# A change to a kernel

A Trainium2 kernel in raw Bass. Each change is traced through the code before it is run; then its result is given, and at the end why.

## The inputs

From the reference program:

~~~python
kernel_name = 'mk_hybrid_d1_jaxref_r8_8c02e3'
~~~

The reference program's inputs, by name, type and shape:

~~~text
L0_attn_a_x: float32 [8, 512, 128]
L0_attn_a_W_qkv: float32 [128, 384]
L0_attn_a_W_out: float32 [128, 128]
L0_attn_b_w_qkv: float32 [384, 128]
L0_attn_b_w_ky: float32 [128, 128]
L0_attn_b_w_proj: float32 [128, 128]
L0_ffn_sg_w: float32 [256, 128]
L0_ffn_su_w: float32 [256, 128]
L0_ffn_sd_w: float32 [128, 256]
L0_ffn_router_w: float32 [8, 128]
L0_ffn_routing_bias: float32 [8]
L0_ffn_wg: float32 [8, 256, 128]
L0_ffn_wu: float32 [8, 256, 128]
L0_ffn_wd: float32 [8, 128, 256]
~~~

## The kernel

This version passes the check below. Parts that the changes do not touch are left out, as marked.

~~~python
from contextlib import ExitStack
import numpy as np
import concourse.bass as bass
from concourse import mybir
F32 = mybir.dt.float32
F32R = mybir.dt.float32r
I32 = mybir.dt.int32
ALU = mybir.AluOpType
ACT = mybir.ActivationFunctionType
AX = mybir.AxisListType
B, T, D = 8, 512, 128
H, HD = 16, 8
TT = T // 128
# ... lines 14 to 25 left out
CHUNKS_1, CHUNKS_2 = (4, 4), (3, 3, 2)
MOST = TT * max(*CHUNKS_1, *CHUNKS_2)
# ... lines 28 to 52 left out
    tables["before"] = np.tile(np.tril(np.ones((ROUTED, ROUTED)), -1).reshape(1, -1), (128, 1))
# ... lines 54 to 63 left out
def build(nc, x_in, ins, out):
    ctx = ExitStack()
    with ctx:
        def sb(name, shape, dtype=F32):
            return ctx.enter_context(nc.sbuf_tensor(name, shape, dtype))
        def sem(name):
            return ctx.enter_context(nc.semaphore(name))
# ... lines 71 to 73 left out
        x_res = sb("x_res", [128, (B + 2) * TT * D])
        const = {k: sb(k, [128, w], F32R if k == "earlier" else F32) for k, w in CONSTANTS.items() if not k.startswith("rope")}
        w = {k: sb(k, [128, n]) for k, n in WEIGHTS.items()}
        ident = const["identity"]
        stats = sb("stats", [128, TT, 6])
        mean_var = sb("mean_var", [128, TT, 2])
        var_eps = sb("var_eps", [128, TT])
        neg_half = sb("neg_half", [128, TT])
        rstd = sb("rstd", [128, TT])
        x_hat = sb("x_hat", [128, TT, D])
        xT = sb("xT", [128, T])
# ... lines 85 to 87 left out
        def signals(engine, prefix, passed=1.0, **steps):
            made = [(sem(f"{prefix}_{name}"), k) for name, k in steps.items()]
# ... lines 90 to 94 left out
        stacks = sb("stacks", [128, 4 * GROUPS * T], F32R)
        ring_a = sb("ring_a", [128, 12 * T])
        ring_b = sb("ring_b", [128, 12 * T])
        r_rows = sb("r_rows", [128, 8 * T])
        values = sb("values", [128, 2, TT, H, OW])
        eps_once, eps_twice = sb("eps_once", [128, 1]), sb("eps_twice", [128, 1])
        kv_bd = ring_b[:, 8 * T:8 * T + D + H]
        oT = sb("oT", [128, T])
        o_tok = sb("o_tok", [128, TT, D])
# ... lines 104 to 107 left out
        loaded_x = [sem(f"loaded_x{n}") for n in range(4)]
        loaded_first, loaded = sem("loaded_first"), sem("loaded")
        setup, set_zero, set_values = sem("setup"), sem("set_zero"), sem("set_values")
# ... lines 111 to 113 left out
        class Norm:
            def __init__(self, name, used, used_count, used_before=0):
# ... lines 116 to 121 left out
                self.go = sem(f"{name}_go")
# ... lines 123 to 205 left out
        def a_tensor_step(pe, b):
# ... lines 207 to 214 left out
            if 1 <= b - AHEAD - 1 <= ffn_1.early:
                ffn_1.tensor_logits(pe, b - AHEAD - 1)
# ... lines 217 to 223 left out
            if b == 8:
                ffn_1.tensor_ranks(pe, 0)
            if b < B:
                a_project_q(pe, b + 1)
            if 1 <= b - AHEAD <= ffn_1.early:
                ffn_1.turn(pe, b - AHEAD)
# ... lines 230 to 274 left out
        def a_vector_step(v, b):
            if 1 <= b - AHEAD <= ffn_1.early:
                ffn_1.vector_bias(v, b - AHEAD)
# ... lines 278 to 284 left out
            if 1 <= b - AHEAD - 1 <= ffn_1.early:
                ffn_1.vector_logits_of(v, b - AHEAD - 1)
# ... lines 287 to 290 left out
            if b == 7:
                ffn_1.vector_first(v, 0)
            if b == 8:
                ffn_1.vector_gates(v, 0)
                ffn_1.vector_pages(v, 0)
                ffn_1.vector_rows(v, 0)
# ... lines 297 to 300 left out
            if 1 <= b - AHEAD <= ffn_1.early:
                ffn_1.vector_low(v, b - AHEAD)
# ... lines 303 to 306 left out
            if 1 <= b - AHEAD + 1 <= ffn_1.early:
                ffn_1.vector_stats(v, b - AHEAD + 1)
            if b == 7:
                ffn_1.vector_second(v, 0)
            if b == 8:
                ffn_1.vector_stats(v, ffn_1.first_late)
                ffn_1.vector_experts(v, 0)
# ... lines 314 to 329 left out
        def a_scalar_step(a, b):
# ... lines 331 to 336 left out
            if 1 <= b - AHEAD <= ffn_1.early:
                ffn_1.scalar_hat(a, b - AHEAD)
            if b <= B:
                a_exponential(a, b, 1)
            if b == 7:
                ffn_1.scalar_exp(a, 0)
            if 1 <= b - AHEAD <= ffn_1.early:
                ffn_1.scalar_parts(a, b - AHEAD)
            if b > 1:
                a_copy_output(a, b)
            if b < B:
                a_exponential(a, b + 1, 0)
        def attn_a_scalar(a):
            na.scalar_copy(a, 1, 7)
            a_exponential(a, 1, 0)
            for b in A_STEPS:
                a_scalar_step(a, b)
        def attn_a_pool(p):
            na.pool_rstd(p, 1)
            nc.gpsimd.memset(x_res[:, B * TT * D:], 0.0).then_inc(set_zero, 1)
            na.pool_rstd(p, 2)
            for b in range(1, B + 1):
                if b + 2 <= B:
                    na.pool_rstd(p, b + 2)
                if 1 <= b - AHEAD + 1 <= ffn_1.early:
                    ffn_1.pool_rstd(p, b - AHEAD + 1)
                if b == 4:
                    p.wait_ge(loaded, 16 * len(rest_loads))
                    nc.gpsimd.tensor_copy(const["earlier"][:], earlier_room).then_inc(split_low, 1)
                if b in (5, 6):
                    g = b - 5
                    whole, high, low = w["w_expert"][:, g * INNER:(g + 1) * INNER], w_shared[:, g, 0, :], w_shared[:, g, 1, :]
                    nc.gpsimd.tensor_copy(high, whole).then_inc(split_high, 1)
                    p.wait_ge(split_high, g + 1)
                    nc.gpsimd.tensor_tensor(low, whole, high.bitcast(F32), ALU.subtract).then_inc(split_low, 1)
# ... lines 372 to 377 stand in the diff
        w_shared = sb("w_shared", [128, 2, 2, INNER], F32R)
        x_rows = r_rows[:].rearrange("p (r t n) -> p r t n", r=B, t=TT)
        fetched = r_rows[:].rearrange("p (r a t n) -> p r a t n", r=4, a=2, t=TT)
        slot_rows = ring_a[:, 0:4 * T].rearrange("p (r s n) -> p r s n", r=4, s=4)
        x_turned = ring_a[:, 4 * T:6 * T].rearrange("p (r n) -> p r n", r=2)
        y_out = sb("y_out", [128, 2, 4, 128])
        silu_out = ring_b[:, 0:2 * T].rearrange("p (r n) -> p r n", r=2)
        hidden = ring_b[:, 4 * T:12 * T].rearrange("p (r n) -> p r n", r=8)
        hidden_turned = ring_b[:, 2 * T:4 * T].rearrange("p (r n) -> p r n", r=2)
        parts = sb("parts", [128, 2, 2, T], F32R)
        f_stats, f_mean_var = sb("f_stats", [128, TT, 6]), sb("f_mean_var", [128, TT, 2])
        f_var_eps, f_rstd, f_nbias, nbias = (sb(k, [128, TT]) for k in ("f_var_eps", "f_rstd", "f_nbias", "nbias"))
        chosen = sb("chosen", [128, MOST * ROUTED], F32R)
        rows_of = sb("rows_of", [128, 2, B * TT], I32)
        gate = sb("gate", [128, 2, B * TT])
        table = sb("table", [1, 2, PAGES], I32)
        by_expert = lambda ap: ap.rearrange("p (t e) -> p t e", e=ROUTED)
        logit_room, passed_room = spare(ROUTED * B * TT), spare(ROUTED * MOST)
        work_room = spare(5 * ROUTED * MOST)
        route_room, picked_room = work_room[:, 0:3 * ROUTED * MOST], work_room[:, 3 * ROUTED * MOST:]
        reached = work_room[0:1, 0:PAGES * ROUTED].rearrange("p (s e) -> p s e", s=PAGES)
        best_room, choice_room = spare(6 * MOST), spare(2 * ROUTED * MOST)
        above_room, place_room, row_f_room = spare(ROUTED * MOST), spare(ROUTED * MOST), spare(2 * MOST)
        sums_room = picked_room[:, 0:2 * ROUTED * ROUTED].rearrange("p (f a e) -> p f a e", f=2, a=ROUTED)
        pages_new, pages_before, pages_end = (spare(2 * ROUTED).rearrange("p (f e) -> p f e", f=2) for _ in range(3))
        over, ahead, limit, room_left, next_row, next_free, opened = (spare(ROUTED) for _ in range(7))
        page_expert, passed_all = spare(PAGES)[0:1], spare(PAGES)[0:1]
        PRODUCTS = ((0, 0), (0, 1), (1, 0))
        CHOSEN, GATED = 14, 18
        PAGED = {"first": 29, "middle": 25, "last": 25}
        RANKS_READ = {"first": 33, "middle": 36, "last": 28}
        ROWS = {"first": 37, "middle": 32, "last": 32}
        SOON_TABLE = 45
        LINKS = {"first": 49, "middle": 42, "last": 38}
        LEAD_STEPS = 12
        SCALAR_LEAD = {1: -11, 2: -10, 4: -7, 6: -6, 8: -5, 10: -4, 11: -1}
        VECTOR_LEAD = {0: -12, 5: -3, 6: -6, 8: -5, 9: -2, 10: -4}
        TENSOR_LEAD = {3: -8, 5: -7, 7: -6, 9: -5}
        class NothingFollows:
            takes_rest = False
            def tensor_step(self, pe, n):
                pass
            def scalar_step(self, a, n):
                pass
            def vector_step(self, v, n):
                pass
            def pool_step(self, p, n):
                pass
        rows_back = [sem(f"rows_back{k}") for k in range(4)]
        x_loaded = [sem(f"x_loaded{k}") for k in range(4)]
        y_stored = [sem(f"y_stored{k}") for k in range(2)]
        class Experts:
            def __init__(self, name, previous, chunks, shared_first, shared_after, adds_after, led=False):
                self.previous, self.led, self.chunks = previous, led, chunks
                self.shared_first, self.shared_after, self.adds_after = shared_first, shared_after, adds_after
                self.following = NothingFollows()
                self.all_pairs, self.all_quads = (PAGES + 1) // 2, (PAGES + 3) // 4
# ... lines 435 to 440 stand in the diff
                (self.turned, self.logits, self.ranks, self.gate_up, self.quad_turned, self.h_turned, self.down,
                 self.shared_y) = (sem(f"{name}_{k}") for k in (
                     "turned", "logits", "ranks", "gate_up", "quad_turned", "h_turned", "down", "shared_y"))
                (self.hat, self.xT_ready, self.x_high, self.exp_ready, self.silu, self.quad_copied, self.h_copied,
                 self.quad_out) = (sem(f"{name}_{k}") for k in (
                     "hat", "xT_ready", "x_high", "exp_ready", "silu", "quad_copied", "h_copied", "quad_out"))
                (self.stats_done, self.mean_done, self.var_ready, self.bias_ready, self.x_low, self.logit_ready, self.chain,
                 self.hidden, self.shared_x, self.first_x, self.x) = (sem(f"{name}_{k}") for k in (
                     "stats_done", "mean_done", "var_ready", "bias_ready", "x_low", "logit_ready", "chain", "hidden",
                     "shared_x", "first_x", "x"))
                self.rstd_ready, self.sent_soon, self.sent = (sem(f"{name}_{k}") for k in ("rstd_ready", "sent_soon", "sent"))
                self.quads_earlier = previous.all_quads if led else 0
                self.batches_earlier = B if led else 0
                self.columns = {}
                self.items, self.down_bank, self.turn_bank_order = self.orders()
            def orders(self):
                items = [("shared", b, c) for b in self.shared_first for c in range(IC)]
                down = [("shared", b) for b in self.shared_first]
                late_turn = lambda n: [("turn", self.batch_turned(n))] if self.first_late <= self.batch_turned(n) <= B else []
                turns = [user for n in range(self.offset) for user in late_turn(n)] + [("quad", 0)]
                for j in range(self.all_pairs):
                    items.append(("pair", j))
                    if j > 1 and j % 2 == 0:
                        down.append(("quad", j // 2 - 1))
                    if j % 2 == 0 and j // 2 + 1 < self.all_quads:
                        turns.append(("quad", j // 2 + 1))
                    for b in self.shared_after.get(j, ()):
                        items += [("shared", b, c) for c in range(IC)]
                        down.append(("shared", b))
                    turns += late_turn(j + self.offset)
                down.append(("quad", self.all_quads - 1))
                return items, down, turns
            def batch_turned(self, n):
                return n + self.first_late - 1
            def wait_batch(self, eng, b):
                eng.wait_ge(self.x, b)
            def first_of(self, c):
                return 1 + sum(self.chunks[:c])
            def last_of(self, c):
                return sum(self.chunks[:c + 1])
            def chunk_ending(self, b):
                return [c for c in range(len(self.chunks)) if b <= self.last_of(c)][0]
            def tiles(self, c):
                return TT * self.chunks[c]
            def own(self, c):
                return slice((self.first_of(c) - 1) * TT, self.last_of(c) * TT)
            def kind(self, c):
                return "first" if c == 0 else "last" if c == len(self.chunks) - 1 else "middle"
# ... lines 489 to 492 left out
            def turn_room(self, b):
                return bank((0 if self.led else 4) if self.is_early(b) else 6)
            def logit_bank(self, b):
                return psum[:, (1 if self.led else 4) if self.is_early(b) else 7, 0:TT * ROUTED]
            def rank_room(self, c, first, last):
                return psum[:, 7 if c == len(self.chunks) - 1 else 4, (MOST + first) * ROUTED:(MOST + last) * ROUTED]
            def parts_of(self, b):
                at = 2 * T * (b - 1)
                if self.led and b in (5, 6):
                    return parts[:, b - 5]
                if self.led and b > 6:
                    at = 2 * T * (b - 3)
                return stacks[:, at:at + 2 * T].rearrange("p (a n) -> p a n", a=2)
            def turned_x(self, b):
                return x_rows[:, B - 1].rearrange("p t n -> p (t n)") if not self.led and self.is_early(b) else xT[:]
# ... lines 508 to 523 left out
            def wait_down_bank(self, pe, user):
                at = self.down_bank.index(user)
                if at == 0:
                    c = len(self.chunks) - 2
# ... lines 528 to 544 left out
            def turn(self, pe, b):
                pe.wait_ge(self.hat, TT * b)
                if self.is_early(b):
                    if b > 1:
                        pe.wait_ge(self.x_low, b - 1)
                        if not self.led:
# ... lines 551 to 556 left out
            def tensor_logits(self, pe, b):
                pe.wait_ge(loaded, 16 * len(rest_loads))
                pe.wait_ge(self.xT_ready, b)
                if not self.led and self.is_early(b):
# ... lines 561 to 567 left out
            def tensor_ranks(self, pe, c):
                pe.wait_ge(self.chain, self.chain_at(c, CHOSEN))
                pe.wait_ge(split_low, 1)
                earlier, ones = const["earlier"][:, 0:128], const["earlier"][:, 128:256]
                some = lambda first, last: chosen[:, first * ROUTED:last * ROUTED]
                gt = self.tiles(c)
                nc.tensor.matmul(self.rank_room(c, 0, gt), earlier, some(0, gt), start=True, stop=False, skip_group_check=True)
                for n in range(1, gt + 1):
                    mm = nc.tensor.matmul(self.rank_room(c, n, gt + 1), ones, some(0, gt + 1 - n), start=False, stop=n == gt,
                                          skip_group_check=True)
                mm.then_inc(self.ranks, 1)
            def shared_gate_up(self, pe, b, c):
# ... lines 580 to 584 left out
                elif k == 0 and self.led:
                    last = len(self.chunks) - 2
# ... lines 587 to 610 left out
            def pair_gate_up(self, pe, j):
# ... lines 612 to 616 left out
                if n == self.quads_soon:
                    pe.wait_ge(self.chain, self.chain_at(len(self.chunks) - 1, LINKS["last"]))
# ... lines 619 to 628 left out
            def pair_turn(self, pe, j):
                k = self.items.index(("pair", j))
                if j == 0:
                    self.previous.wait_done(pe)
# ... lines 633 to 637 left out
                        mm = nc.tensor.transpose(bank(5)[:, at:at + 128], hidden[:, k % 8, at:at + 128], ident[:])
                mm.then_inc(self.h_turned, 1)
            def pair_down(self, pe, j):
                pe.wait_ge(self.h_copied, j + 1)
                if j % 2 == 0:
                    self.wait_down_bank(pe, ("quad", j // 2))
                for m, i in enumerate(self.pair_slots(j)):
                    for c in range(IC):
                        at = (m * IC + c) * 128
                        mm = nc.tensor.matmul(tiles(bank(4))[:, i % 4, :], hidden_turned[:, j % 2, at:at + 128],
                                              w["w_expert"][:, bass.ds(self.columns[j][m] + (2 * INNER + c * D), D)],
                                              start=c == 0, stop=c == IC - 1)
                mm.then_inc(self.down, 1)
            def tensor_shared(self, pe, b):
                self.shared_gate_up(pe, b, 0)
                self.shared_gate_up(pe, b, 1)
                self.shared_down(pe, b)
            def lead_turn(self, pe, k):
                if 1 <= k - 1 <= self.early:
                    self.turn(pe, k - 1)
                if k in (9, 14):
                    self.tensor_ranks(pe, (9, 14).index(k))
            def lead_tensor(self, pe, k):
                if 1 <= k - 2 <= self.early:
                    self.tensor_logits(pe, k - 2)
                if k - 17 in self.shared_first:
                    self.tensor_shared(pe, k - 17)
            def late_tensor(self, pe, n):
                if self.first_late <= n + self.first_late - 2 <= B:
                    self.tensor_logits(pe, n + self.first_late - 2)
                if self.first_late <= self.batch_turned(n) <= B:
                    self.turn(pe, self.batch_turned(n))
            def tensor(self, pe):
                if self.led:
                    self.previous.wait_done(pe)
# ... lines 673 to 678 stand in the diff
                        self.late_tensor(pe, n)
                    self.shared_down(pe, self.shared_first[-1])
                self.quad_turn(pe, 0)
                for j in range(self.all_pairs):
                    self.pair_gate_up(pe, j)
                    if j + self.offset == self.scored + 1:
                        self.tensor_ranks(pe, len(self.chunks) - 1)
                    if j > 0:
                        self.pair_turn(pe, j - 1)
                    if j > 1:
                        self.pair_down(pe, j - 2)
                    if j % 2 == 0 and j // 2 + 1 < self.all_quads:
                        self.quad_turn(pe, j // 2 + 1)
                    for b in self.shared_after.get(j, ()):
                        self.tensor_shared(pe, b)
                    self.late_tensor(pe, j + self.offset)
                    if j - self.lead_from in TENSOR_LEAD:
                        self.following.tensor_step(pe, TENSOR_LEAD[j - self.lead_from])
                self.pair_down(pe, self.all_pairs - 2)
                self.pair_turn(pe, self.all_pairs - 1)
                self.pair_down(pe, self.all_pairs - 1)
                for n in range(self.all_pairs - self.lead_from, LEAD_STEPS):
                    if n in TENSOR_LEAD:
                        self.following.tensor_step(pe, TENSOR_LEAD[n])
            def scalar_hat(self, a, b):
                a.wait_ge(self.bias_ready, b)
                for t in range(TT):
                    nc.scalar.activation(x_rows[:, b - 1, t, :], xs(b, t), ACT.Identity, bias=f_nbias[:, t:t + 1],
                                         scale=f_rstd[:, t:t + 1]).then_inc(self.hat, 1)
            def scalar_parts(self, a, b):
                a.wait_ge(self.turned, b)
                a.wait_ge(self.logits, b - 1)
                nc.scalar.copy(self.turned_x(b), self.turn_room(b)).then_inc(self.xT_ready, 1)
                if self.led and b in (5, 6):
                    self.previous.wait_parts_stored(a)
                nc.scalar.copy(self.parts_of(b)[:, 0, :], self.turn_room(b)).then_inc(self.x_high, 1)
            def scalar_exp(self, a, c):
                first, last = self.first_of(c) - 1, self.last_of(c)
# ... lines 717 to 761 left out
            def lead_scalar(self, a, k):
# ... lines 763 to 768 left out
                if k - 17 in self.shared_first:
                    self.scalar_shared(a, k - 17)
            def late_scalar(self, a, n):
                if n == self.scored:
                    self.scalar_exp(a, len(self.chunks) - 1)
                if self.first_late + n <= B:
                    self.scalar_hat(a, self.first_late + n)
                if self.first_late <= self.batch_turned(n) <= B:
                    self.scalar_parts(a, self.batch_turned(n))
            def scalar(self, a):
                if not self.led:
                    for n, b in enumerate(self.shared_first):
                        self.scalar_shared(a, b)
                        self.late_scalar(a, n)
                self.quad_copy(a, 0)
                for j in range(self.all_pairs):
                    self.pair_silu(a, j)
                    if j > 0:
                        self.pair_copy(a, j - 1)
                    if j % 2 == 0 and j // 2 + 1 < self.all_quads:
                        self.quad_copy(a, j // 2 + 1)
                    if j % 2 == 1 and j > 2:
                        self.quad_evict(a, (j - 3) // 2)
                    if j % 2 == 0 and j > 3:
                        self.quad_store(a, (j - 4) // 2)
                    for b in self.shared_after.get(j, ()):
                        self.scalar_shared(a, b)
                    self.late_scalar(a, j + self.offset)
                    if j - self.lead_from in SCALAR_LEAD:
                        self.following.scalar_step(a, SCALAR_LEAD[j - self.lead_from])
                self.pair_copy(a, self.all_pairs - 1)
                self.quad_store(a, self.all_quads - 2)
                self.quad_evict(a, self.all_quads - 1)
                self.quad_store(a, self.all_quads - 1)
                for n in range(self.all_pairs - self.lead_from, LEAD_STEPS):
                    if n in SCALAR_LEAD:
                        self.following.scalar_step(a, SCALAR_LEAD[n])
            def pool_rstd(self, p, b):
                p.wait_ge(self.var_ready, b)
                nc.gpsimd.tensor_tensor(f_rstd[:], f_var_eps[:], neg_half[:], ALU.pow).then_inc(self.rstd_ready, 1)
            def send(self, p, c, first=0, last=None):
                if first == 0:
                    p.wait_ge(self.chain, self.chain_at(c, ROWS[self.kind(c)]))
                    if c == 0:
                        p.wait_ge(x_zeroed, 16)
                gt, at = self.tiles(c), self.own(c).start
                for k in range(first, 2 * gt if last is None else min(last, 2 * gt)):
                    n, t = divmod(k, gt)
# ... lines 817 to 822 stand in the diff
                    out=fetched[:, b % 4, n, t, :], out_offset=None,
                    in_=y_sorted[0:pages_of(self.last_of(self.chunk_ending(b))) * 128, :],
                    in_offset=bass.IndirectOffsetOnAxis(ap=rows_of[:, n, at:at + 1], axis=0)
                    ).then_inc(rows_back[b % 4], 16)
            def wait_fetch(self, p, b):
                c = self.chunk_ending(b)
# ... lines 829 to 835 stand in the diff
                if b > 4:
                    p.wait_ge(self.x, b - 4)
            def fetch(self, p, b):
                self.wait_fetch(p, b)
# ... lines 840 to 847 stand in the diff
                    self.wait_fetch(p, b)
                self.fetch_tile(p, b, k // TT, k % TT)
            def lead_pool(self, p, k):
                if 1 <= k + 1 <= self.early:
                    self.pool_rstd(p, k + 1)
                if k == 15:
                    self.pool_rstd(p, self.first_late)
                if 11 <= k < 19:
                    self.send(p, 0, 3 * (k - 11), 3 * (k - 10))
                if 19 <= k:
                    self.send(p, 1, 3 * (k - 19), 3 * (k - 18))
            def pool(self, p):
                if self.led:
                    self.send(p, 1, 3 * (2 * DUS + 3 - 19))
# ... lines 862 to 868 stand in the diff
                    nc.gpsimd.memset(values[:], 0.0).then_inc(set_values, 1)
# ... lines 870 to 876 stand in the diff
                    sp.wait_ge(a_feat, 2 * (B + 1))
                for n in range(self.all_quads):
                    first, many = self.quad_slots(n)
                    if n == 0:
                        sp.wait_ge(self.sent_soon, 16 * 2 * self.tiles(0))
                    if n == self.quads_soon:
                        sp.wait_ge(self.sent, 16 * 2 * (TT * B - self.tiles(0)))
                    if n > 3:
                        sp.wait_ge(self.quad_turned, n - 3)
                    sp.dma_start(slot_rows[:, n % 4, 0:many, :],
                                 x_sorted[first * 128:(first + many) * 128, :].rearrange("(s p) d -> p s d", p=128)
                                 ).then_inc(x_loaded[n % 4], 16)
            def vector_stats(self, v, b):
                self.previous.wait_batch(v, b)
                for t in range(TT):
                    nc.vector.bn_stats(f_stats[:, t, :], xs(b, t)).then_inc(self.stats_done, 1)
                v.wait_ge(self.stats_done, TT * b)
                v.wait_ge(self.hat, TT * (b - 1))
                for t in range(TT):
                    nc.vector.bn_aggr(f_mean_var[:, t, :], f_stats[:, t, :]).then_inc(self.mean_done, 1)
                v.wait_ge(self.mean_done, TT * b)
                nc.vector.tensor_scalar(f_var_eps[:], f_mean_var[:, :, 1], LN_EPS, None, ALU.add).then_inc(self.var_ready, 1)
            def vector_bias(self, v, b):
                v.wait_ge(self.rstd_ready, b)
                nc.vector.scalar_tensor_tensor(f_nbias[:], f_mean_var[:, :, 0], -1.0, f_rstd[:], ALU.mult, ALU.mult
                                               ).then_inc(self.bias_ready, 1)
            def vector_low(self, v, b):
                v.wait_ge(self.x_high, b)
                part = self.parts_of(b)
                nc.vector.tensor_tensor(part[:, 1, :], self.turn_room(b), part[:, 0, :].bitcast(F32), ALU.subtract
                                        ).then_inc(self.x_low, 1)
            def rooms(self, c):
                gt = self.tiles(c)
                of = lambda room, n, k: room[:, n * MOST * k:n * MOST * k + gt * k]
                route = [by_expert(of(route_room, n, ROUTED)) for n in range(3)]
# ... lines 912 to 1114 left out
            def add_routed(self, v, b):
                v.wait_ge(rows_back[b % 4], 16 * 2 * TT * ((self.batches_earlier + b - 1) // 4 + 1))
                v.wait_ge(self.shared_x, self.shared_count(b))
                for n in range(2):
                    for t in range(TT):
                        at = (b - 1) * TT + t
                        ins = nc.vector.scalar_tensor_tensor(xs(b, t), fetched[:, b % 4, n, t, :], gate[:, n, at:at + 1],
                                                             xs(b, t), ALU.mult, ALU.add)
                        if n == 0:
                            ins.then_inc(self.first_x, 1)
                    if n == 0:
                        v.wait_ge(self.first_x, TT * b)
                ins.then_inc(self.x, 1)
            def lead_vector(self, v, k):
# ... lines 1129 to 1145 left out
                if k == 14:
                    self.vector_stats(v, self.first_late)
                if k in (11, 16):
                    self.vector_experts(v, (11, 16).index(k))
                if k - 17 in self.shared_first:
                    self.vector_shared(v, k - 17)
            def late_logits(self, v, n):
                b = n + self.first_late - 3
                if self.first_late <= b <= B:
                    self.vector_logits_of(v, b)
            def late_vector(self, v, n):
                last = len(self.chunks) - 1
                if self.first_late <= self.batch_turned(n) <= B:
                    self.vector_low(v, self.batch_turned(n))
                if self.first_late + n + 1 <= B:
                    self.vector_stats(v, self.first_late + n + 1)
                if n == self.scored:
                    self.vector_first(v, last)
                    self.vector_second(v, last)
                if n == self.scored + 1:
# ... lines 1166 to 1168 left out
                if n == self.scored + 2:
                    self.vector_experts(v, last)
            def vector(self, v):
                late = self.first_late
                if not self.led:
                    for n, b in enumerate(self.shared_first):
# ... lines 1175 to 1182 left out
                    self.add_shared(v, self.shared_first[-1])
                for j in range(self.all_pairs):
# ... lines 1185 to 1190 left out
                    for b in self.shared_after.get(j, ()):
# ... lines 1192 to 1194 left out
                    for b in self.adds_after.get(j, ()):
                        self.add_routed(v, b)
# ... lines 1197 to 1201 left out
                if not self.following.takes_rest:
                    for b in range(1, B + 1):
                        if not any(b in some for some in self.adds_after.values()):
                            self.add_routed(v, b)
# ... lines 1206 to 1222 left out
        v_tok = sb("v_tok", [128, 2, TT, D])
        delta = sb("delta", [128, T])
# ... lines 1225 to 1254 left out
        class LogAttention:
            takes_rest = True
            def __init__(self, previous):
                self.previous, self.following = previous, None
                self.all_quads = previous.all_quads
                self.made, self.a_score, self.sums, self.b_score, self.weighted = (
                    sem(f"b_{k}") for k in ("made", "a_score", "sums", "b_score", "weighted"))
                (self.hat, self.xT_ready, self.v_tok, self.high, self.exp, self.ln, self.agg_read, self.r_ready, self.delta_link,
                 self.d_log, self.d_ready) = (sem(f"b_{k}") for k in (
                     "hat", "xT_ready", "v_tok", "high", "exp", "ln", "agg_read", "r_ready", "delta_link", "d_log", "d_ready"))
                (self.stats_done, self.mean_done, self.var_ready, self.bias_ready, self.low, self.clip, self.abs,
                 self.q_ready, self.v_ready, self.corrected, self.emptied, self.o_ready, self.x) = (sem(f"b_{k}") for k in (
                     "stats_done", "mean_done", "var_ready", "bias_ready", "low", "clip", "abs", "q_ready", "v_ready",
                     "corrected", "emptied", "o_ready", "x"))
                self.rstd_ready, self.mask_a, self.mask_b = (sem(f"b_{k}") for k in ("rstd_ready", "mask_a", "mask_b"))
                self.stored = sem("b_stored")
                self.loaded_a = [sem(f"b_loaded_a{k}") for k in range(2)]
                self.loaded_b = [sem(f"b_loaded_b{k}") for k in range(2)]
# ... lines 1273 to 1514 left out
            def vector_stats(self, v, b):
                self.previous.wait_batch(v, b + 1)
# ... lines 1517 to 1574 left out
                nc.vector.tensor_tensor(oT[:], bank(5), delta_v, ALU.add).then_inc(self.emptied, 1)
            def divide(self, v, b):
                v.wait_ge(self.d_ready, b + 1)
                v.wait_ge(self.emptied, 2 * b + 2)
                nc.vector.tensor_tensor(oT[:], oT[:], d_buf[:], ALU.mult).then_inc(self.o_ready, 1)
            def add_output(self, v, b):
                self.wait_made(v, "y", b)
                nc.vector.tensor_tensor(xs(b + 1, 0, TT), bank(7), xs(b + 1, 0, TT), ALU.add).then_inc(self.x, 1)
            def vector_step(self, v, n):
                (a, i), m = divmod(n, DUS), n - DUS - LAG
                in_a, in_b = 0 <= n < STEPS_A, 0 <= m < STEPS_A
                if i == 8 and 0 <= a - 2 < B:
                    self.empty(v, a - 2)
                if in_b:
                    self.abs_scores(v, m, 0)
                if 0 <= n - 1 < STEPS_A:
                    self.clip_exps(v, n - 1, 1)
                if in_b:
                    self.abs_scores(v, m, 1)
                if i == 8 and 0 <= a < B:
                    self.copy_values(v, a)
                if i == 2 and 0 <= a - 1 < B:
                    self.split_low(v, "qr", a - 1)
                if i == 2 and 0 <= a - 3 < B:
                    self.add_output(v, a - 3)
                if i in (4, 5, 6) and 0 <= a + 1 < B:
                    self.split_low(v, ("q", "ky", "k")[i - 4], a + 1)
                if i == 8 and 0 <= a + 2 < B:
                    self.vector_bias(v, a + 2)
                if in_a:
                    self.clip_exps(v, n, 0)
                if i == 1 and 0 <= a - 1 < B:
                    self.scale_q(v, a - 1)
                if i == 7 and 0 <= a + 2 < B:
                    self.vector_stats(v, a + 2)
                if i == 9 and 0 <= a - 2 < B:
# ... lines 1611 to 1618 stand in the diff
                for n in range(STEPS_A + 2 * DUS + 3):
                    self.vector_step(v, n)
            def mask(self, p, room, i):
                columns = [column for _, kb, column, q0, _ in PIECES[i] if q0 == kb * 128]
                if columns == [0, 256]:
                    parts_of = [bass.AP(room.tensor, room.offset, [room.ap[0], [256, 8], [1, 128]])]
                else:
                    parts_of = [bass.AP(room.tensor, room.offset + c, [room.ap[0], [T, 4], [1, 128]]) for c in columns]
                for part in parts_of:
                    ins = nc.gpsimd.affine_select(out=part, in_=part, pattern=[[0, part.ap[1][1]], [1, 128]],
                                                  compare_op=ALU.is_ge, fill=0.0, base=0, channel_multiplier=-1)
                return ins
            def pool_step(self, p, n):
                (a, i), m = divmod(n, DUS), n - DUS - LAG
                if i == 8 and 0 <= a + 2 < B:
                    p.wait_ge(self.var_ready, a + 3)
                    nc.gpsimd.tensor_tensor(rstd[:], var_eps[:], neg_half[:], ALU.pow).then_inc(self.rstd_ready, 1)
                if 0 <= m - 1 < STEPS_A:
                    p.wait_ge(self.ln, 2 * m)
                    self.mask(p, ring[:, (m - 1) % RING], (m - 1) % DUS).then_inc(self.mask_b, 1)
                if 0 <= n - 1 < STEPS_A:
                    p.wait_ge(self.clip, 2 * n)
                    self.mask(p, exps[:, (n - 1) % RING], (n - 1) % DUS).then_inc(self.mask_a, 1)
                if n >= 1:
                    self.previous.late_fetch(p, n - 1)
                if 0 <= n - STEPS_A:
                    self.following.lead_pool(p, n - STEPS_A)
            def pool(self, p):
                for n in range(STEPS_A + 2 * DUS + 3):
                    self.pool_step(p, n)
            def store_split(self, sp, name, b):
                u = SPLITS.index((name, b))
                sp.wait_ge(self.low, u + 1)
                sp.wait_ge(self.stored, 64 * u)
                into = dram_stack[name][b % 3].rearrange("(g r d) n -> r g d n", r=PARTS, d=HD)
# ... lines 1654 to 1661 left out
                if b > 0:
                    sp.wait_ge(self.a_score, 2 * (DUS * (b - 1) + 5 * (p + 1)))
                for s in (2 * p, 2 * p + 1):
                    self.load_stack(sp, "q", b, s, self.loaded_a[p])
                    self.load_stack(sp, "ky", b, s, self.loaded_a[p])
            def wait_b_read(self, sp, b, p):
                if b > 0:
                    sp.wait_ge(self.abs, 2 * (DUS * (b - 1) + 5 * (p + 1)))
            def sync(self, sp):
                for a in range(-1, B + 1):
                    b = a - 1
                    if 0 <= a < B:
                        self.load_a(sp, a, 1)
                    if b >= 0:
                        self.wait_b_read(sp, b, 0)
                        sp.wait_ge(self.stored, 64 * (SPLITS.index(("k", b)) + 1))
                        for s in range(2):
                            self.load_stack(sp, "k", b, s, self.loaded_b[0])
                        self.store_split(sp, "qr", b)
                        sp.wait_ge(self.stored, 64 * (SPLITS.index(("qr", b)) + 1))
                        for s in range(2):
                            self.load_stack(sp, "qr", b, s, self.loaded_b[0])
                    if a + 1 < B:
                        self.store_split(sp, "q", a + 1)
                        self.store_split(sp, "ky", a + 1)
                        sp.wait_ge(self.stored, 64 * (SPLITS.index(("ky", a + 1)) + 1))
                        self.load_a(sp, a + 1, 0)
                        self.store_split(sp, "k", a + 1)
                    if b >= 0:
                        self.wait_b_read(sp, b, 1)
                        for s in range(2, 4):
                            self.load_stack(sp, "k", b, s, self.loaded_b[1])
                            self.load_stack(sp, "qr", b, s, self.loaded_b[1])
        class AttentionDone:
            def wait_batch(self, eng, b):
# ... lines 1697 to 1708 stand in the diff
        @block.sync
        def _(s):
            def load(name, signal):
                dst = {"rope_q": ring_b[:, 0:2 * T], "rope_k": ring_b[:, 2 * T:2 * T + 2 * TT * D],
                       "earlier": earlier_room}.get(name)
                if dst is None:
                    dst = (const[name] if name in const else w[name])[:]
                s.dma_start(dst, ins[name]).then_inc(signal, 16)
            for n in range(B):
                if n == 1:
                    for name in first_loads:
                        load(name, loaded_first)
                s.dma_start(tiles(x_res[:, n * TT * D:(n + 1) * TT * D]),
                            x_in[n * T:(n + 1) * T, :].rearrange("(t p) d -> p t d", p=128)
                            ).then_inc(loaded_x[min(n, 3)], 16)
            for name in rest_loads:
                load(name, loaded)
            s.wait_ge(set_zero, 1)
            zeros = x_res[:, B * TT * D:B * TT * D + D].unsqueeze(1).broadcast_to([128, PAGES, D])
            s.dma_start(x_sorted.rearrange("(s p) d -> p s d", p=128), zeros).then_inc(x_zeroed, 16)
            ffn_1.sync(s)
            log_attn.sync(s)
            ffn_2.sync(s)
            for b in range(1, B + 1):
                target = out[(b - 1) * T:b * T, :].rearrange("(t p) d -> p t d", p=128)
                ffn_2.wait_batch(s, b)
                s.dma_start(target, tiles(xs(b, 0, TT))).then_inc(stored, 16)
            s.wait_ge(stored, 16 * B)
        @block.gpsimd
        def _(p):
            start(p, "pool")
            nc.gpsimd.memset(neg_half[:], -0.5).then_inc(setup, 1)
            nc.gpsimd.memset(v_ones[:, :, :, D:D + 1], 1.0).then_inc(setup, 1)
            nc.gpsimd.memset(eps_once[:], EPS).then_inc(setup, 1)
            nc.gpsimd.memset(eps_twice[:], 2 * EPS).then_inc(setup, 1)
            p.wait_ge(setup, SETUP)
            attn_a_pool(p)
            ffn_1.pool(p)
# ... lines 1747 to 1749 left out
        def _(v):
            start(v, "vector")
            attn_a_vector(v)
            ffn_1.vector(v)
# ... lines 1754 to 1756 left out
        def _(a):
# ... lines 1758 to 1760 left out
            ffn_1.scalar(a)
# ... lines 1762 to 1764 left out
        def _(pe):
# ... lines 1766 to 1770 left out
            ffn_1.tensor(pe)
# ... lines 1772 to 1808 left out
~~~

## The check

Each version is built for the chip and then run in the instruction-level simulator with its race detector on. The run must end, and the outputs must be finite and agree with the reference within bounds. A version can fail by a data race, a semaphore race, a deadlock, NaN or inf, wrong values, a read of memory that it has not written, or a refusal by the build. The simulator fills memory that was never written with NaN and refuses most reads of bytes that still belong to an earlier tile.

## Change 1, to the kernel above

~~~diff
--- before.py
+++ after.py
@@ -372,6 +372,11 @@
             ffn_1.send(p, 0, 0, 20)
             ffn_1.pool_rstd(p, ffn_1.first_late)
             ffn_1.send(p, 0, 20)
+        pause_room, paused, pauses = sb("pause_room", [128, 384]), sem("paused"), [0]
+        def pause(p):
+            pauses[0] += 1
+            nc.gpsimd.memset(pause_room[:], 0.0).then_inc(paused, 1)
+            p.wait_ge(paused, pauses[0])
         split_high, split_low, x_zeroed = sem("split_high"), sem("split_low"), sem("x_zeroed")
         x_sorted = nc.dram_tensor("x_sorted", (PAGES * 128, D), F32, kind="Internal").ap()
         y_sorted = nc.dram_tensor("y_sorted", (PAGES * 128, D), F32, kind="Internal").ap()
@@ -435,6 +440,7 @@
                 self.early = B - chunks[-1]
                 self.first_late = self.early + 1
                 self.quads_soon = (2 * chunks[0] * TT - ROUTED + 1) // 4
+                self.first_in_rest = 7 if led else 4
                 self.offset = 0 if led else len(shared_first)
                 self.scored = B - self.first_late + 3
                 self.lead_from = self.all_pairs - 9
@@ -673,6 +679,8 @@
                 else:
                     for n, b in enumerate(self.shared_first):
                         self.shared_gate_up(pe, b, 0)
+                        if n == self.scored + 1:
+                            self.tensor_ranks(pe, len(self.chunks) - 1)
                         if n > 0:
                             self.shared_down(pe, b - 1)
                         self.shared_gate_up(pe, b, 1)
@@ -817,6 +825,7 @@
                     nc.gpsimd.indirect_dma_start(
                         out=x_sorted, out_offset=bass.IndirectOffsetOnAxis(ap=rows_of[:, n, at + t:at + t + 1], axis=0),
                         in_=x_rows[:, (at + t) // TT, t % TT, :], in_offset=None).then_inc(self.sent_soon if c == 0 else self.sent, 16)
+                    pause(p)
             def fetch_tile(self, p, b, n, t):
                 at = (b - 1) * TT + t
                 nc.gpsimd.indirect_dma_start(
@@ -829,7 +838,7 @@
                 if b == 1:
                     p.wait_ge(self.sent_soon, 16 * 2 * self.tiles(0))
                     p.wait_ge(self.sent, 16 * 2 * (TT * B - self.tiles(0)))
-                if b == self.first_of(c):
+                if b in (self.first_of(c), self.first_in_rest):
                     quads = self.quads_earlier + (pages_of(self.last_of(c)) + 3) // 4
                     for k in range(2):
                         p.wait_ge(y_stored[k], 16 * ((quads + 1 - k) // 2))
@@ -840,8 +849,10 @@
                 for n in range(2):
                     for t in range(TT):
                         self.fetch_tile(p, b, n, t)
+                        if b <= 4:
+                            pause(p)
             def late_fetch(self, p, k):
-                b, k = self.first_late + k // (2 * TT), k % (2 * TT)
+                b, k = self.first_in_rest + k // (2 * TT), k % (2 * TT)
                 if b > B:
                     return
                 if k == 0:
@@ -862,7 +873,7 @@
                 for b in range(self.first_late + 1, B + 1):
                     self.pool_rstd(p, b)
                 self.send(p, len(self.chunks) - 1)
-                for b in range(1, self.first_late):
+                for b in range(1, self.first_in_rest):
                     self.fetch(p, b)
                 if self.following.takes_rest:
                     p.wait_ge(a_sum, B + 1)
@@ -870,7 +881,7 @@
                     self.following.pool_step(p, -12)
                     self.following.pool_step(p, -2)
                 else:
-                    for b in range(self.first_late, B + 1):
+                    for b in range(self.first_in_rest, B + 1):
                         self.fetch(p, b)
             def sync(self, sp):
                 if not self.led:
@@ -1611,8 +1622,8 @@
                     self.divide(v, a - 2)
                 if i == 9 and 0 <= a - 1 < B:
                     self.correct(v, a - 1)
-                if i == 0 and self.previous.first_late <= self.previous.first_late - 1 + a <= B:
-                    self.previous.add_routed(v, self.previous.first_late - 1 + a)
+                if i == 0 and self.previous.first_in_rest <= self.previous.first_in_rest - 1 + a <= B:
+                    self.previous.add_routed(v, self.previous.first_in_rest - 1 + a)
                 if 0 <= n - STEPS_A:
                     self.following.lead_vector(v, n - STEPS_A)
             def vector(self, v):
@@ -1697,12 +1708,12 @@
                 eng.wait_ge(a_x, b + 1)
             def wait_done(self, eng):
                 self.wait_batch(eng, B)
-        ffn_1 = Experts("f1", AttentionDone(), CHUNKS_1, shared_first=(1, 2, 3),
-                        shared_after={3: (4,), 7: (5,), 9: (6,), 29: (7,), 31: (8,)}, adds_after={26: (1,), 29: (2,), 31: (3,), 34: (4,)})
+        ffn_1 = Experts("f1", AttentionDone(), CHUNKS_1, shared_first=tuple(range(1, B + 1)),
+                        shared_after={}, adds_after={26: (1,), 29: (2,), 33: (3,)})
         log_attn = LogAttention(ffn_1)
         ffn_2 = Experts("f2", log_attn, CHUNKS_2, shared_first=(1, 2, 3),
                         shared_after={1: (4,), 3: (5,), 5: (6,), 29: (7,), 33: (8,)},
-                        adds_after={23: (1,), 25: (2,), 28: (3,), 34: (4,)}, led=True)
+                        adds_after={23: (1,), 27: (2,), 30: (3,), 34: (4,)}, led=True)
         ffn_1.following, log_attn.following = log_attn, ffn_2
         stored = sem("stored")
         block = ctx.enter_context(nc.Block())
~~~

### Trace

1. Hunks, in order.
- `pause_room` [128, 384] F32 (1536 bytes per partition), semaphore `paused`, Python counter `pauses`, and function `pause(p)`.
- `self.first_in_rest` = 4 for ffn_1, 7 for ffn_2.
- `tensor_ranks` added in the prelude at `n == self.scored + 1`.
- `pause(p)` after each scatter in `send`.
- `wait_fetch` condition now `b in (self.first_of(c), self.first_in_rest)`.
- `fetch` pauses for b <= 4; `late_fetch` starts at `first_in_rest`.
- `pool`: both fetch ranges split at `first_in_rest`.
- Log attention adds routed batches from `first_in_rest`.
- ffn_1: `shared_first` = 1..8, `shared_after` empty, adds {26:1, 29:2, 33:3}. ffn_2: adds 2 and 3 at 27 and 30.

2. Pause. `nc.gpsimd.memset(pause_room[:], 0.0).then_inc(paused, 1)` is followed by `p.wait_ge(paused, pauses[0])`. Call 1 waits for 1, call 2 for 2. Call count: ffn_1 sends 2*16 + 2*16 = 64 and fetches 3*8 = 24; ffn_2 sends 64 and fetches 4*8 = 32; total 184. The sole incrementer is Pool, and each memset completes before the next starts. The skill's GPSIMD page says consecutive Pool instructions do not order the cores; here the wait orders the two writes. SBUF memset by Pool is legal. `pause` is defined in `build` before any block body runs, so the name resolves. The space total cannot be formed, since several sizes are left out; growth is 1.5 KiB.

3. Constants for ffn_1: chunks (4, 4), `early` = 4, `first_late` = 5, `scored` = 8 - 5 + 3 = 6, `offset` = 8. Does the last `tensor_ranks` still get issued exactly once? In the pair loop `j + self.offset == self.scored + 1` means j = -1, never. In the prelude n = 7 exists, once. For ffn_2, `led` skips the prelude; offset 0, scored 4, j = 5 as before. So once each.

4. Late turns in ffn_1: `batch_turned(n)` = n + 4, so n = 1..4 give batches 5..8. `orders()` lists them over `range(self.offset)` and then ("quad", 0). The tensor body issues `late_tensor(pe, n)` for n 0..7, then `quad_turn(pe, 0)`. The lists agree. At j = 0, batch 12 exceeds B. Down order: shared 1..8, then quads; `shared_down` in the prelude ends with batch 8 and `pair_down` follows. They agree too. Items: 16 shared, then pairs.

5. Do shared batches 5..8 have their parts in time? `shared_gate_up(5)` runs at n = 4; `turn(5)` at n = 1, `scalar_parts(5)` at n = 1, `vector_low(5)` at n = 1. Batch 8 is used at n = 7, turned at n = 4. Each producer precedes its consumer in every queue, so a wait for `x_low` cannot cycle. The wait lines of `shared_gate_up` are left out. `parts_of(8)` uses stacks from 14T, as it did, since `led` is false.

6. Does `tensor_ranks` at n = 7 deadlock? It waits for `chain_at(1, CHOSEN)`. Vector's `late_vector(v, 6)` issues `vector_first` and `vector_second`. Those need logits 8: `tensor_logits` at n = 5 (n + 3 = 8), `late_logits` at n = 6 (6 + 2 = 8). Scalar's `late_scalar(a, 6)` issues `scalar_exp`. Vector's n = 6 work needs at most gate-ups of batch 7 and its silu, issued by PE and ACT at n = 6, before the rank wait. `shared_down(7)` and `shared_gate_up(8, 1)` come after ranks on PE; could vector need them at n = 6? By printed tensor order, the step-6 down is batch 6, issued at n = 6. The vector prelude body is left out apart from `add_shared` of the last. Nothing printed closes a cycle.

7. Bank 7 at the ranks: `logit_bank(8)` is also bank 7. `start=True` clears bits only, and the columns begin at MOST*ROUTED. Logits 8 were written before by the same PE, whose matmuls complete in program order, and read by vector before CHOSEN. Chunk 0's ranks in bank 4 are guarded by the `at == 0` branch of `wait_down_bank`.

8. Does adding the shared output early damage a norm input? `add_shared(8)` follows down(8), which depends on parts of 8, on `turn` (`pe.wait_ge(self.hat, TT * b)`) and thus on all four hats reading `xs(8, t)`. Ordered by that chain. Stats for 8 come at vector n = 2, the same queue, with `stats_done` waited.

9. Expert tables: `vector_experts(last)` is at n = 8, j = 0, formerly j = 5. PE waits `LINKS["last"]` at the pair of quad 6 (`quads_soon` = 25//4 = 6, taking ROUTED as 8). Vector issues it long before. Table row writes are left out.

10. Batch 4's fetch. Pool's `fetch` covers 1..3. `late_fetch(p, n - 1)`: steps 1..8 are batch 4, 9..16 batch 5, 33..40 batch 8. Batch 4, k = 0: `wait_fetch` waits y_stored for chunk 0. Batch 5 equals `first_of(1)` and waits all quads plus `x` >= 1. Batch 8 waits `x` >= 4, which vector gives at n = 10; the pool is then at 33. Does that cycle? `add_routed(4)` at a = 1, i = 0 (n = 10) waits `rows_back[0]` >= 16*8*1 = 128, filled at pool steps 1..8, whose waits `clip` 2n <= 16 need vector steps no later than 8. No cycle. Batch 8 waits for 256 at n = 50, filled by step 40.

11. Fetched slot reuse: batch 4 writes slot 0 (x_rows 0 and 1). Those rows were read by sends; batch 1 waited `sent_soon` and `sent` fully on this same queue. Batch 8 rewrites slot 0 after `x` >= 4. Other users of r_rows in log attention are not printed.

12. Stats of log attention: `self.previous.wait_batch(v, b + 1)`. Index 1 is at lead step -3, lead_from + 5, needing x >= 2. With 36 pairs (71 pages) that is j = 32, and add 2 is at 29. Index 2 at n = 7 needs 3; add 3 at j = 33. Index 3 at n = 17 needs 4; added at n = 10. Index 7 at n = 57 needs 8; added at 50. All on the same queue, in order. `takes_rest` is true, so no second add of batch 4 occurs.

13. Correction to step 10's range: ffn_2 has `first_in_rest` 7 = `first_late`, so its wait set is still {1, 4, 7} and its pool ranges are unchanged. Its adds 2 and 3 move later, still before 34; fetch 4 uses slot 0, needing no x wait. `rows_back[0]` for it: (8+3)//4+1 = 3 rounds, from f1's 4 and 8 and this one. It matches.

14. Weighing: no fault follows from the printed lines. The riskiest new access is the vector read of `fetched` slot 0 for batch 4 inside attention, closed by `v.wait_ge(rows_back[b % 4], ...)` at 128 with the fetches at pool steps 1..8. Remaining risk lies in left-out lines: the vector prelude, the SBUF total, and the waits of `shared_gate_up`. The forecast is a pass.

Verdict before the run: it passes the check (chance of passing: 80 in 100).

### Result

The version passed the check. It also gave the right result on a Trainium2 chip.

## Why change 1 passed

A near version deadlocked:

~~~text
DeadlockException: Deadlock detected!
simulate(): machine quiescent with 18 timeline(s) still parked — deadlock:
  core 0 I-2971: parked on SemWait { wait: SyncWait { sync_type: semaphore, id: 152, ant_name: Some("f1_ranks"), wait_mode: sem_ge_imm, wait_value: Some(2), wait_reg: None }, receive_overhead_ns: 7 }
  core 0 I-5277: parked on SemWait { wait: SyncWait { sync_type: semaphore, id: 155, ant_name: Some("f1_h_turned"), wait_mode: sem_ge_imm, wait_value: Some(1), wait_reg: None }, receive_overhead_ns: 8 }
[cut]
~~~

From that version to this one:

~~~diff
--- before.py
+++ after.py
@@ -680,4 +680,6 @@
                     for n, b in enumerate(self.shared_first):
                         self.shared_gate_up(pe, b, 0)
+                        if n == self.scored + 1:
+                            self.tensor_ranks(pe, len(self.chunks) - 1)
                         if n > 0:
                             self.shared_down(pe, b - 1)
~~~

The riskiest edit is `shared_first=tuple(range(1, B + 1))`. It makes `self.offset = 0 if led else len(shared_first)` equal 8 for `ffn_1`. There `first_late` is 5 and `self.scored` is 8 - 5 + 3 = 6. The pair loop issues the last chunk's ranks only if `j + self.offset == self.scored + 1`, so j would have to be -1. Before the change the offset was 3 and j = 4 met it. The new prelude line `if n == self.scored + 1:` now calls `self.tensor_ranks(pe, len(self.chunks) - 1)` at n = 7, once.

Its inputs come earlier. Logits 8 are issued by PE at n = 5 and read by `late_logits` at n = 6. `scalar_exp` and `vector_first` are also issued at n = 6, before PE has to pass the rank wait.

The near version lacks just those two lines. `mm.then_inc(self.ranks, 1)` then runs only for chunk 0, and the message shows I-2971 parked on `f1_ranks` with `wait_value: Some(2)`. The second printed wait, `f1_h_turned` at 1, is likely a consequence: `pair_turn` for pair 0 is never reached or finished because vector is stuck.

The deciding rule comes from the code: each positive count waited for needs enough increments that are really issued to reach it, and here the second one on `f1_ranks` has to come from some loop trip.

The trace in hindsight. The forecast was right. Step 3 decided it: it found that j = -1 never occurs and that n = 7 issues the ranks once. Steps 4 and 6 supported it by checking the order lists and the producers of the chain. Steps 5, 6, 7 and 9 rested partly on left-out lines: the waits of `shared_gate_up`, the vector prelude, the body of the `at == 0` branch, and the table row writes. Step 9 also took ROUTED as 8. The result settles the open doubts about the prelude, the space total and those waits as far as the check goes, and the chip run gave the right result.

To carry over. When work moves from a main loop into a prelude and a loop offset depends on its length, solve every `j + offset == constant` test for j on each engine, and confirm that each one still fires exactly once in one of the two loops.
